# Message stage with per-half product buffers and added vector-engine waits; both scatter accumulators moved into one SBUF tensor on separate partition rows

A Trainium2 kernel in raw Bass, reviewed for correctness before it was run.

## The reference

~~~python
import numpy as np
import jax
import jax.numpy as jnp
def _softmax(x, axis=-1):
    return jax.nn.softmax(x, axis=axis)
def _gelu(x):
    return jax.nn.gelu(x, approximate=True)
def _silu(x):
    return jax.nn.silu(x)
def _sigmoid(x):
    return jax.nn.sigmoid(x)
def _layernorm(x, axis=-1, eps=1e-05):
    m = jnp.mean(x, axis=axis, keepdims=True)
    v = jnp.var(x, axis=axis, keepdims=True)
    return (x - m) / jnp.sqrt(v + eps)
def _scatter_add(tgt, idx, src, axis=0):
    return tgt.at[idx].add(src)
def _segment_sum(src, seg, n):
    return jax.ops.segment_sum(src, seg, n)
kernel_name = 'mk_gnn_preln_d2_gnn_r8_002305'
def setup_inputs(seed: int=0):
    np.random.seed(seed)
    _w = jnp.asarray
    def _rec_inputs():
        import jax
        import jax.numpy as jnp
        _gk = jax.random.key(seed)
        x = -0.0005121 + 1.001 * jax.random.normal(jax.random.fold_in(_gk, 1), (12500, 32), jnp.float32)
        src = jax.random.randint(jax.random.fold_in(_gk, 2), (200000,), 0, 12500, jnp.int32)
        dst = jax.random.randint(jax.random.fold_in(_gk, 3), (200000,), 0, 12500, jnp.int32)
        _o = jnp.argsort(dst, stable=True)
        src = src[_o]
        dst = dst[_o]
        edge_attr_32 = 0.000216709 + 1.00012 * jax.random.normal(jax.random.fold_in(_gk, 12), (200000, 32), jnp.float32)
        edge_attr_4 = 0.000714719 + 1.00021 * jax.random.normal(jax.random.fold_in(_gk, 13), (200000, 4), jnp.float32)
        return (x, src, dst, edge_attr_32, edge_attr_4)
    x, src, dst, edge_attr_32, edge_attr_4 = _rec_inputs()
    def _L0_gnn_setup():
        import jax, jax.numpy as jnp
        import numpy as np
        MUL = 8
        N_NODES = 12500
        N_EDGES = 100000
        EDGE_DIM = 32
        MLP_DIM = 64
        W_NUMEL = 4 * MUL * MUL
        ALPHA = 0.25
        C110 = 1.0 / np.sqrt(3.0)
        SI_SCALE = 1.0 / np.sqrt(MUL)
        key = jax.random.key(seed)
        ks = jax.random.split(key, 10)
        node_attr = jax.random.normal(ks[0], (N_NODES, 4 * MUL), dtype=jnp.float32)
        edge_index = jax.random.randint(ks[1], (2, N_EDGES), 0, N_NODES, dtype=jnp.int64)
        edge_sh = jax.random.normal(ks[2], (N_EDGES, 4), dtype=jnp.float32)
        edge_feat = jax.random.normal(ks[3], (N_EDGES, EDGE_DIM), dtype=jnp.float32)
        W1 = jax.random.normal(ks[4], (EDGE_DIM, MLP_DIM), dtype=jnp.float32) / np.sqrt(EDGE_DIM)
        b1 = jnp.zeros((MLP_DIM,), dtype=jnp.float32)
        W2 = jax.random.normal(ks[5], (MLP_DIM, W_NUMEL), dtype=jnp.float32) / np.sqrt(MLP_DIM)
        b2 = jnp.zeros((W_NUMEL,), dtype=jnp.float32)
        si_w0 = jax.random.normal(ks[6], (MUL, MUL), dtype=jnp.float32)
        si_w1 = jax.random.normal(ks[7], (MUL, MUL), dtype=jnp.float32)
        return {'node_attr': node_attr, 'edge_index': edge_index, 'edge_sh': edge_sh, 'edge_feat': edge_feat, 'W1': W1, 'b1': b1, 'W2': W2, 'b2': b2, 'si_w0': si_w0, 'si_w1': si_w1}
    _L0_gnn_all = _L0_gnn_setup()
    _L0_gnn_in = {k: v for k, v in _L0_gnn_all.items() if k in ('W1', 'b1', 'W2', 'b2', 'si_w0', 'si_w1')}
    del _L0_gnn_all
    def _L1_gnn_setup():
        import jax, jax.numpy as jnp
        import numpy as np
        N_NODES = 12500
        N_EDGES = 200000
        D_FEAT = 32
        key = jax.random.key(seed)
        k_feat, k_src, k_dst = jax.random.split(key, 3)
        feat = jax.random.normal(k_feat, (N_NODES, D_FEAT), dtype=jnp.float32)
        eps = jnp.zeros((1,), dtype=jnp.float32)
        edge_src = jax.random.randint(k_src, (N_EDGES,), 0, N_NODES, dtype=jnp.int32)
        edge_dst = jax.random.randint(k_dst, (N_EDGES,), 0, N_NODES, dtype=jnp.int32)
        return {'feat': feat, 'eps': eps, 'edge_src': edge_src, 'edge_dst': edge_dst}
    _L1_gnn_all = _L1_gnn_setup()
    _L1_gnn_in = {k: v for k, v in _L1_gnn_all.items() if k in ('eps',)}
    del _L1_gnn_all
    return {'x': x, 'src': src, 'dst': dst, 'edge_attr_32': edge_attr_32, 'edge_attr_4': edge_attr_4, 'L0_gnn_W1': _L0_gnn_in['W1'], 'L0_gnn_b1': _L0_gnn_in['b1'], 'L0_gnn_W2': _L0_gnn_in['W2'], 'L0_gnn_b2': _L0_gnn_in['b2'], 'L0_gnn_si_w0': _L0_gnn_in['si_w0'], 'L0_gnn_si_w1': _L0_gnn_in['si_w1'], 'L1_gnn_eps': _L1_gnn_in['eps']}
def reference(x, src, dst, edge_attr_32, edge_attr_4, L0_gnn_W1, L0_gnn_b1, L0_gnn_W2, L0_gnn_b2, L0_gnn_si_w0, L0_gnn_si_w1, L1_gnn_eps):
    import jax
    import jax.numpy as jnp
    def _L0_gnn_ref(node_attr, edge_index, edge_sh, edge_feat, W1, b1, W2, b2, si_w0, si_w1):
        import jax, jax.numpy as jnp
        import numpy as np
        MUL = 8
        N_NODES = 12500
        N_EDGES = 100000
        EDGE_DIM = 32
        MLP_DIM = 64
        W_NUMEL = 4 * MUL * MUL
        ALPHA = 0.25
        C110 = 1.0 / np.sqrt(3.0)
        SI_SCALE = 1.0 / np.sqrt(MUL)
        n = node_attr.shape[0]
        e = edge_sh.shape[0]
        h = jax.nn.relu(edge_feat @ W1 + b1)
        w = (h @ W2 + b2).reshape(e, 4, MUL, MUL)
        w_000, w_011, w_101, w_110 = (w[:, 0], w[:, 1], w[:, 2], w[:, 3])
        s = node_attr[:, :MUL]
        v = node_attr[:, MUL:].reshape(n, MUL, 3)
        src, dst = (edge_index[0], edge_index[1])
        s_e = s[src]
        v_e = v[src]
        sh0 = edge_sh[:, 0]
        sh1 = edge_sh[:, 1:4]
        m0 = ALPHA * (jnp.einsum('ei,eio->eo', s_e * sh0[:, None], w_000) + C110 * jnp.einsum('eim,em,eio->eo', v_e, sh1, w_110))
        m1 = ALPHA * (jnp.einsum('ei,em,eio->eom', s_e, sh1, w_011) + jnp.einsum('eim,eio->eom', v_e * sh0[:, None, None], w_101))
        out0 = jax.ops.segment_sum(m0, dst, num_segments=n)
        out1 = jax.ops.segment_sum(m1.reshape(e, MUL * 3), dst, num_segments=n).reshape(n, MUL, 3)
        out0 = out0 + SI_SCALE * (s @ si_w0)
        out1 = out1 + SI_SCALE * jnp.einsum('nim,io->nom', v, si_w1)
        return jnp.concatenate([out0, out1.reshape(n, MUL * 3)], axis=-1)
    def _L1_gnn_ref(feat, eps, edge_src, edge_dst):
        import jax, jax.numpy as jnp
        import numpy as np
        N_NODES = 12500
        N_EDGES = 200000
        D_FEAT = 32
        neigh = jax.ops.segment_sum(feat[edge_src], edge_dst, num_segments=feat.shape[0])
        return (1.0 + eps) * feat + neigh
    edge_index = jnp.stack([src, dst])
    h = jnp.maximum(_layernorm(x, axis=-1), 0.0)
    x = x + _L0_gnn_ref(h, edge_index, edge_attr_4, edge_attr_32, L0_gnn_W1, L0_gnn_b1, L0_gnn_W2, L0_gnn_b2, L0_gnn_si_w0, L0_gnn_si_w1)
    h = jnp.maximum(_layernorm(x, axis=-1), 0.0)
    x = x + _L1_gnn_ref(h, L1_gnn_eps, src, dst)
    return x
_drawn_inputs = setup_inputs
def setup_inputs(seed=0):
    import zlib
    import numpy as np
    out = dict(_drawn_inputs(seed))
    spreads = {'L0_gnn_b1': (0.0, 0.1), 'L0_gnn_b2': (0.0, 0.1)}
    factors = {}
    for name, (base, spread) in spreads.items():
        noise = np.random.default_rng([zlib.crc32(name.encode()), seed]).standard_normal(out[name].shape)
        drawn = base * np.exp(spread * noise) if base else spread * noise
        out[name] = jnp.asarray(drawn.astype(out[name].dtype))
    for name, factor in factors.items():
        out[name] = (out[name] * factor).astype(out[name].dtype)
    return out
~~~

## The kernel before

This version failed with a data race:

~~~text
RaceCondition: Single-core race (core 0)
WRITE(prod_bc) without proper synchronization with prior op READ(prod_bc) which is DVE instruction #40, but this WRITE is only synchronized with DVE instructions through #39.
Prior Instruction I-1569 : DVE TensorReduce wait:S[s_prod_bc]>=4 out=[dt.float32@sums_set:[[256, 128], [1, 128]]] in=[dt.float32@prod_bc_set:[[1024, 128], [8, 128], [1, 8]]] op=AluOpType.add axis=AxisListType.X  update:S[s_sum_bc]++1
Current Instruction I-1573 : DVE TensorTensor wait:S[s_w_mm]>=2 out=[dt.float32@prod_bc_set:[[1024, 128], [256, 4], [1, 64]]] in=[dt.float32@w_ps1_set+128:[[1024, 128], [256, 4], [1, 64]], dt.float32@z0_set+128:[[256, 128], [32, 4], [0, 8], [1, 8]]] op=AluOpType.mult  update:S[s_prod_bc]++1
~~~

~~~python
from contextlib import ExitStack
import numpy as np
import concourse.bass as bass
from concourse import mybir
from concourse.alu_op_type import AluOpType as ALU
F32 = mybir.dt.float32
I32 = mybir.dt.int32
ACT = mybir.ActivationFunctionType
AX = mybir.AxisListType
P = 128
N_NODES, D = 12500, 32
N_EDGES, D_EDGE, D_MLP, MUL = 200000, 32, 64, 8
SLOTS = -(-N_NODES // P)
NODES = SLOTS * P
TILES = 8
GROUP = TILES * P
QUAD = TILES // 2 * P
GROUPS = 2 * -(-N_EDGES // (2 * GROUP))
EDGES = GROUPS * GROUP
PAIRS = GROUPS // 2
WIN = P
W_NUMEL = 4 * MUL * MUL
ALPHA = 0.25
C110 = 1.0 / float(np.sqrt(3.0))
SI_SCALE = 1.0 / float(np.sqrt(MUL))
EPS = 1e-5
CHUNK = 16
CHUNKS = -(-SLOTS // CHUNK)
def build(nc, x, src, dst_groups, dst_tiles, edge_t, sh, w1, b1, w2, b2, si0, si1, eps, out):
    table_1 = nc.dram_tensor("table_1", (NODES, D), F32).ap()
    table_2 = nc.dram_tensor("table_2", (NODES, D), F32).ap()
    group_table = nc.dram_tensor("group_table", (GROUPS * 2,), I32).ap()
    ctx = ExitStack()
    with ctx:
        def sb(name, shape, dt=F32):
            return ctx.enter_context(nc.sbuf_tensor(name, shape, dt))
        def ps(name, shape):
            return ctx.enter_context(nc.psum_tensor(name, shape, F32))
        def sem(name):
            return ctx.enter_context(nc.semaphore(name))
        x_nm = sb("x_nm", [P, SLOTS, D])
        h_nm = sb("h_nm", [P, SLOTS, D])
        scratch = sb("scratch", [P, SLOTS, D])
        stat = sb("stat", [P, 4, SLOTS])
        eps_ln = sb("eps_ln", [P, 1])
        eps_gin = sb("eps_gin", [P, 1])
        one_plus_eps = sb("one_plus_eps", [P, 1])
        iota_i = sb("iota_i", [P, P], I32)
        iota = sb("iota", [P, P])
        identity = sb("identity", [P, P])
        w1_sb = sb("w1_sb", [D_EDGE, D_MLP])
        b1_sb = sb("b1_sb", [D_MLP, 1])
        w2_sb = sb("w2_sb", [D_MLP + 1, W_NUMEL])
        si_sb = sb("si_sb", [P, P])
        h_t = sb("h_t", [P, 2, P])
        dst_g = sb("dst_g", [PAIRS, 2, GROUP], I32)
        lo_hi = sb("lo_hi", [PAIRS, 2, 2])
        base_flag = sb("base_flag", [PAIRS, 2, 2], I32)
        table = sb("table", [P, GROUPS, 2], I32)
        flags = sb("flags", [1, GROUPS])
        ones_row = sb("ones_row", [1, GROUPS])
        far_upto = sb("far_upto", [1, GROUPS])
        past = sb("past", [PAIRS, 2])
        far_rounds = sb("far_rounds", [1, GROUPS], I32)
        dst_i = sb("dst_i", [P, GROUPS * TILES], I32)
        dst_loc = sb("dst_loc", [P, GROUPS * TILES])
        idx = [sb(f"idx{j}", [P, TILES], I32) for j in range(2)]
        z = [sb(f"z{j}", [P, TILES, D]) for j in range(2)]
        sh_sb = [sb(f"sh{j}", [P, TILES, 4]) for j in range(2)]
        edge_sb = [sb(f"edge{j}", [D_EDGE, GROUP]) for j in range(2)]
        hid = [sb(f"hid{q}", [D_MLP + 1, QUAD]) for q in range(2)]
        onehot = [sb(f"onehot{j}", [P, TILES, WIN]) for j in range(2)]
        msg = [sb(f"msg{j}", [P, TILES, D]) for j in range(2)]
        u = sb("u", [P, TILES, 2 * MUL])
        v_sh = sb("v_sh", [P, TILES, MUL, 3])
        prod_a = sb("prod_a", [P, 4, MUL, 2 * MUL])
        prod_bc = sb("prod_bc", [P, 4, 4, MUL, MUL])
        sums = sb("sums", [P, TILES, 4, MUL])
        p_sh = sb("p_sh", [P, TILES, 3, MUL])
        far = sb("far", [P, TILES])
        onehot_far = sb("onehot_far", [P, TILES, WIN])
        acc = [sb(f"acc{k}", [D, NODES + WIN]) for k in range(2)]
        hid_ps = [ps(f"hid_ps{q}", [P, QUAD]) for q in range(2)]
        w_ps = [ps(f"w_ps{q}", [P, 4, W_NUMEL]) for q in range(2)]
        win_ps = ps("win_ps", [P, 2, WIN])
        far_ps = ps("far_ps", [P, WIN])
        s_x = sem("s_x")
        s_weights = sem("s_weights")
        s_dst = sem("s_dst")
        s_group_out = sem("s_group_out")
        s_group_in = sem("s_group_in")
        s_si = sem("s_si")
        s_iota = sem("s_iota")
        s_iota_f = sem("s_iota_f")
        s_ident = sem("s_ident")
        s_zero = sem("s_zero")
        s_ones = sem("s_ones")
        s_lo_hi = sem("s_lo_hi")
        s_past = sem("s_past")
        s_w2 = sem("s_w2")
        s_inv = sem("s_inv")
        s_flags = sem("s_flags")
        s_eps = sem("s_eps")
        s_base = sem("s_base")
        s_tables = sem("s_tables")
        s_ln = sem("s_ln")
        s_sq = sem("s_sq")
        s_std = sem("s_std")
        s_h = sem("s_h")
        s_table = [sem("s_table1"), sem("s_table2")]
        s_ht = sem("s_ht")
        s_ht_sb = sem("s_ht_sb")
        s_si_mm = sem("s_si_mm")
        s_x1 = sem("s_x1")
        s_nm = [sem("s_nm1"), sem("s_nm2")]
        s_nm_add = [sem("s_nm_add1"), sem("s_nm_add2")]
        s_x3 = sem("s_x3")
        s_out = sem("s_out")
        s_idx = [[sem(f"s_idx{k}{j}") for j in range(2)] for k in range(2)]
        s_z = [[sem(f"s_z{k}{j}") for j in range(2)] for k in range(2)]
        s_sh = [sem(f"s_sh{j}") for j in range(2)]
        s_edge = [sem(f"s_edge{j}") for j in range(2)]
        s_hid_mm = sem("s_hid_mm")
        s_hid = sem("s_hid")
        s_w_mm = sem("s_w_mm")
        s_onehot = [sem(f"s_onehot{k}") for k in range(2)]
        s_vsh = sem("s_vsh")
        s_u = sem("s_u")
        s_prod_bc = sem("s_prod_bc")
        s_prod = sem("s_prod")
        s_sum_bc = sem("s_sum_bc")
        s_sum_a = sem("s_sum_a")
        s_q = sem("s_q")
        s_msg = sem("s_msg")
        s_win = [sem(f"s_win{k}") for k in range(2)]
        s_acc = [sem(f"s_acc{k}") for k in range(2)]
        s_started = sem("s_started")
        s_far_done = sem("s_far_done")
        s_far_dst = [sem(f"s_far_dst{k}") for k in range(2)]
        s_far_onehot = [sem(f"s_far_onehot{k}") for k in range(2)]
        s_far_win = [sem(f"s_far_win{k}") for k in range(2)]
        s_far_acc = [sem(f"s_far_acc{k}") for k in range(2)]
        block = ctx.enter_context(nc.Block())
        @block.sync
        def _(sp):
            sp.dma_start(x_nm[:, :, :], x).then_inc(s_x, 16)
            sp.dma_start(eps_gin[:, :], eps.to_broadcast([P, 1])).then_inc(s_weights, 16)
            sp.dma_start(w1_sb[:, :], w1).then_inc(s_weights, 16)
            sp.dma_start(b1_sb[:, :], b1).then_inc(s_weights, 16)
            sp.dma_start(w2_sb[0:D_MLP, :], w2).then_inc(s_weights, 16)
            sp.dma_start(w2_sb[D_MLP:D_MLP + 1, :], b2).then_inc(s_weights, 16)
            sp.dma_start(dst_g[:, :, :], dst_groups).then_inc(s_dst, 16)
            sp.dma_start(dst_i[:, :], dst_tiles).then_inc(s_dst, 16)
            sp.wait_ge(s_zero, 1)
            for b in range(P // MUL):
                sp.dma_start(si_sb[b * MUL:(b + 1) * MUL, b * MUL:(b + 1) * MUL],
                             si0 if b % 4 == 0 else si1).then_inc(s_si, 16)
            def loads(g, i, j, first):
                if not first:
                    sp.wait_ge(s_z[0][j], 16 * TILES * i)
                sp.dma_start(idx[j][:, :], src[g, :, :]).then_inc(s_idx[0][j], 16)
                if not first:
                    sp.wait_ge(s_hid_mm, 2 * g - 2)
                sp.dma_start(edge_sb[j][:, :], edge_t[g, :, :]).then_inc(s_edge[j], 16)
                if not first:
                    sp.wait_ge(s_msg, g - 1)
                sp.dma_start(sh_sb[j][:, :, :], sh[g, :, :, :]).then_inc(s_sh[j], 16)
            for j in range(2):
                loads(j, 0, j, True)
            sp.wait_ge(s_h, 1)
            sp.dma_start(table_1.rearrange("(p s) d -> p s d", s=SLOTS), h_nm[:, :, :])\
              .then_inc(s_table[0], 16)
            sp.wait_ge(s_base, 2)
            sp.dma_start(group_table.rearrange("(p n) -> p n", n=4),
                         base_flag[:, :, :].rearrange("p a b -> p (a b)")).then_inc(s_group_out, 16)
            sp.wait_ge(s_group_out, 16)
            sp.dma_start(table[:, :, :].rearrange("p a b -> p (a b)"),
                         group_table.partition_broadcast(P)).then_inc(s_group_in, 16)
            with sp.Fori(1, PAIRS) as i:
                for j in range(2):
                    loads(2 * i + j, i, j, False)
            for j in range(2):
                sp.wait_ge(s_z[0][j], 16 * TILES * PAIRS)
                sp.dma_start(idx[j][:, :], src[j, :, :]).then_inc(s_idx[1][j], 16)
            sp.wait_ge(s_h, 2)
            sp.dma_start(table_2.rearrange("(p s) d -> p s d", s=SLOTS), h_nm[:, :, :])\
              .then_inc(s_table[1], 16)
            with sp.Fori(1, PAIRS) as i:
                for j in range(2):
                    sp.wait_ge(s_z[1][j], 16 * TILES * i)
                    sp.dma_start(idx[j][:, :], src[2 * i + j, :, :]).then_inc(s_idx[1][j], 16)
            for c in range(CHUNKS):
                a, b = c * CHUNK, min((c + 1) * CHUNK, SLOTS)
                sp.wait_ge(s_nm_add[1], c + 1)
                sp.dma_start(out[:, a:b, :], x_nm[:, a:b, :]).then_inc(s_out, 16)
            sp.wait_ge(s_out, 16 * CHUNKS)
        @block.gpsimd
        def _(pool):
            pool.iota(iota_i[:, :], pattern=[[1, P]], base=0, channel_multiplier=0).then_inc(s_iota, 1)
            pool.memset(identity[:, :], 0.0).then_inc(s_ident, 1)
            pool.memset(si_sb[:, :], 0.0).then_inc(s_zero, 1)
            pool.wait_ge(s_ident, 1)
            pool.affine_select(out=identity[:, :], in_=identity[:, :], compare_op=ALU.not_equal,
                               fill=1.0, base=0, pattern=[[-1, P]], channel_multiplier=1)\
                .then_inc(s_ident, 1)
            for k in range(2):
                pool.memset(acc[k][:, :], 0.0).then_inc(s_zero, 1)
            def gather(k, table_dram, i, j):
                pool.wait_ge(s_idx[k][j], 16 * (i + 1))
                pool.sem_inc(s_started, 1)
                for t in range(TILES):
                    pool.indirect_dma_start(
                        out=z[j][:, t, :], out_offset=None, in_=table_dram,
                        in_offset=bass.IndirectOffsetOnAxis(ap=idx[j][:, t:t + 1], axis=0),
                    ).then_inc(s_z[k][j], 16)
            pool.wait_ge(s_table[0], 16)
            for j in range(2):
                gather(0, table_1, 0, j)
            with pool.Fori(1, PAIRS) as i:
                for j in range(2):
                    pool.wait_ge(s_prod, 2 * (2 * i + j) - 2)
                    gather(0, table_1, i, j)
            pool.wait_ge(s_table[1], 16)
            for j in range(2):
                gather(1, table_2, 0, j)
            with pool.Fori(1, PAIRS) as i:
                for j in range(2):
                    pool.wait_ge(s_win[1], 2 * i + j - 1)
                    gather(1, table_2, i, j)
        @block.scalar
        def _(act):
            def norm(k):
                act.wait_ge(s_ln, 3 * k + 2)
                act.activation(scratch[:, :, :], h_nm[:, :, :], ACT.Square).then_inc(s_sq, 1)
                act.wait_ge(s_ln, 3 * k + 3)
                act.wait_ge(s_eps, 1)
                act.activation(stat[:, 2, :], stat[:, 1, :], ACT.Sqrt, bias=eps_ln[:, :],
                               scale=1.0 / D).then_inc(s_std, 1)
            norm(0)
            for n in range(-(-SLOTS // 4)):
                rows = min(4, SLOTS - 4 * n) * D
                act.wait_ge(s_ht, n + 1)
                if n >= 2:
                    act.wait_ge(s_si_mm, n - 1)
                act.activation(h_t[0:rows, n % 2, :], hid_ps[n % 2][0:rows, 0:P], ACT.Copy,
                               scale=SI_SCALE).then_inc(s_ht_sb, 1)
            act.wait_ge(s_weights, 80)
            act.wait_ge(s_ones, 2)
            def hidden(g, first):
                for q in range(2):
                    act.wait_ge(s_hid_mm, 2 * g + q + 1)
                    if not first:
                        act.wait_ge(s_w_mm, 2 * g + q - 1)
                    act.activation(hid[q][0:D_MLP, :], hid_ps[q][0:D_MLP, :], ACT.Relu,
                                   bias=b1_sb[:, :]).then_inc(s_hid, 1)
            hidden(0, True)
            hidden(1, False)
            with act.Fori(1, PAIRS) as i:
                for j in range(2):
                    hidden(2 * i + j, False)
            norm(1)
        @block.tensor
        def _(pe):
            def scatter(k, gg, j, rows):
                flag = pe.value_load(table[0:1, gg, 1:2], min_val=0, max_val=1)
                with pe.If(flag):
                    done = pe.value_load(far_rounds[0:1, bass.ds(gg, 1)], min_val=0, max_val=GROUPS * SLOTS)
                    with pe.Fori(0, SLOTS) as w:
                        pe.wait_ge(s_far_onehot[k], done + w + 1)
                        pe.wait_ge(s_far_acc[k], done + w)
                        for t in range(TILES):
                            mm = pe.matmul(far_ps[0:D, :], rows[:, t, :], onehot_far[:, t, :],
                                           start=(t == 0), stop=(t == TILES - 1))
                        mm.then_inc(s_far_win[k], 1)
                for t in range(TILES):
                    mm = pe.matmul(win_ps[0:D, j, :], rows[:, t, :], onehot[j][:, t, :],
                                   start=(t == 0), stop=(t == TILES - 1))
                mm.then_inc(s_win[k], 1)
            def to_node_major(k):
                for c in range(CHUNKS):
                    if c >= 2:
                        pe.wait_ge(s_nm_add[k], c - 1)
                    nm = w_ps[c % 2][:, 0:2, :].rearrange("p a (s d) -> p (a s) d", d=D)
                    for s in range(c * CHUNK, min((c + 1) * CHUNK, SLOTS)):
                        mm = pe.matmul(nm[:, s % CHUNK, :], acc[k][:, s:NODES:SLOTS],
                                       identity[0:D, 0:D], start=True, stop=True)
                    mm.then_inc(s_nm[k], 1)
            pe.wait_ge(s_ident, 2)
            pe.wait_ge(s_h, 1)
            pe.wait_ge(s_si, 16 * (P // MUL))
            n_fours = -(-SLOTS // 4)
            def self_product(n):
                rows = min(4, SLOTS - 4 * n) * D
                c = n // 4
                nm = w_ps[c % 2][:, 0:2, :].rearrange("p a d -> p (a d)")
                pe.wait_ge(s_ht_sb, n + 1)
                if n % 4 == 0 and c >= 2:
                    pe.wait_ge(s_x1, c - 1)
                pe.matmul(nm[:, (n % 4) * P:(n % 4) * P + rows], h_t[0:rows, n % 2, :],
                          si_sb[0:rows, 0:rows], start=True, stop=True).then_inc(s_si_mm, 1)
            for n in range(n_fours):
                rows = min(4, SLOTS - 4 * n) * D
                if n >= 2:
                    pe.wait_ge(s_ht_sb, n - 1)
                pe.transpose(hid_ps[n % 2][0:rows, 0:P],
                             h_nm[:, 4 * n:4 * n + rows // D, :].rearrange("p s d -> p (s d)"),
                             identity[:, :]).then_inc(s_ht, 1)
                if n >= 1:
                    self_product(n - 1)
            self_product(n_fours - 1)
            pe.wait_ge(s_w2, 3)
            pe.wait_ge(s_weights, 80)
            def weights(g, i, j, first):
                pe.wait_ge(s_edge[j], 16 * (i + 1))
                for q in range(2):
                    if first:
                        pe.wait_ge(s_ht_sb, n_fours)
                    else:
                        pe.wait_ge(s_hid, 2 * g + q - 1)
                    pe.matmul(hid_ps[q][0:D_MLP, :], w1_sb[:, :],
                              edge_sb[j][:, q * QUAD:(q + 1) * QUAD],
                              start=True, stop=True).then_inc(s_hid_mm, 1)
                for q in range(2):
                    pe.wait_ge(s_hid, 2 * g + q + 1)
                    if first:
                        pe.wait_ge(s_x1, CHUNKS)
                    else:
                        pe.wait_ge(s_prod, 2 * g + q - 1)
                    for t in range(4):
                        mm = pe.matmul(w_ps[q][:, t, :], hid[q][:, t * P:(t + 1) * P], w2_sb[:, :],
                                       start=True, stop=True)
                    mm.then_inc(s_w_mm, 1)
            pe.wait_ge(s_tables, 2)
            weights(0, 0, 0, True)
            weights(1, 0, 1, False)
            pe.wait_ge(s_msg, 1)
            scatter(0, 0, 0, msg[0])
            with pe.Fori(1, PAIRS) as i:
                for j in range(2):
                    g = 2 * i + j
                    weights(g, i, j, False)
                    pe.wait_ge(s_msg, g)
                    scatter(0, g - 1, 1 - j, msg[1 - j])
            pe.wait_ge(s_msg, GROUPS)
            scatter(0, GROUPS - 1, 1, msg[1])
            pe.wait_ge(s_acc[0], GROUPS)
            to_node_major(0)
            def neighbours(g, i, j, first):
                pe.wait_ge(s_z[1][j], 16 * TILES * (i + 1))
                pe.wait_ge(s_onehot[1], g + 1)
                if not first:
                    pe.wait_ge(s_acc[1], g - 1)
                scatter(1, g, j, z[j])
            for j in range(2):
                neighbours(j, 0, j, True)
            with pe.Fori(1, PAIRS) as i:
                for j in range(2):
                    neighbours(2 * i + j, i, j, False)
            pe.wait_ge(s_acc[1], GROUPS)
            to_node_major(1)
        @block.vector
        def _(dve):
            def norm(k):
                dve.tensor_reduce(stat[:, 0, :], x_nm[:, :, :], AX.X, ALU.add).then_inc(s_ln, 1)
                dve.wait_ge(s_ln, 3 * k + 1)
                dve.scalar_tensor_tensor(
                    out=h_nm[:, :, :], in0=stat[:, 0, :].unsqueeze(2).broadcast_to([P, SLOTS, D]),
                    scalar=-1.0 / D, in1=x_nm[:, :, :], op0=ALU.mult, op1=ALU.add).then_inc(s_ln, 1)
                dve.wait_ge(s_sq, k + 1)
                dve.tensor_reduce(stat[:, 1, :], scratch[:, :, :], AX.X, ALU.add).then_inc(s_ln, 1)
                dve.wait_ge(s_std, k + 1)
                dve.reciprocal(stat[:, 3, :], stat[:, 2, :]).then_inc(s_inv, 1)
                dve.wait_ge(s_inv, k + 1)
                dve.scalar_tensor_tensor(
                    out=h_nm[:, :, :], in0=h_nm[:, :, :], scalar=0.0,
                    in1=stat[:, 3, :].unsqueeze(2).broadcast_to([P, SLOTS, D]),
                    op0=ALU.max, op1=ALU.mult).then_inc(s_h, 1)
            dve.memset(eps_ln[:, :], EPS).then_inc(s_eps, 1)
            dve.memset(ones_row[:, :], 1.0).then_inc(s_eps, 1)
            for q in range(2):
                dve.memset(hid[q][D_MLP:D_MLP + 1, :], 1.0).then_inc(s_ones, 1)
            dve.wait_ge(s_x, 16)
            norm(0)
            dve.wait_ge(s_dst, 32)
            dve.tensor_reduce(lo_hi[:, :, 0], dst_g[:, :, :], AX.X, ALU.min).then_inc(s_lo_hi, 1)
            dve.tensor_reduce(lo_hi[:, :, 1], dst_g[:, :, :], AX.X, ALU.max).then_inc(s_lo_hi, 1)
            dve.wait_ge(s_lo_hi, 2)
            dve.scalar_tensor_tensor(out=past[:, :], in0=lo_hi[:, :, 1], scalar=float(-WIN),
                                     in1=lo_hi[:, :, 0], op0=ALU.add, op1=ALU.subtract)\
               .then_inc(s_past, 1)
            dve.tensor_copy(base_flag[:, :, 0], lo_hi[:, :, 0]).then_inc(s_base, 1)
            dve.wait_ge(s_past, 1)
            dve.tensor_scalar(base_flag[:, :, 1], past[:, :], 0.0, None, ALU.is_ge).then_inc(s_base, 1)
            dve.wait_ge(s_weights, 80)
            part_a = w2_sb[:, 0:2 * MUL * MUL].rearrange("k (o i) -> k o i", i=2 * MUL)
            dve.tensor_scalar(part_a[:, :, MUL:], part_a[:, :, MUL:], ALPHA * C110, None, ALU.mult)\
               .then_inc(s_w2, 1)
            dve.tensor_scalar(part_a[:, :, 0:MUL], part_a[:, :, 0:MUL], ALPHA, None, ALU.mult)\
               .then_inc(s_w2, 1)
            dve.tensor_scalar(w2_sb[:, 2 * MUL * MUL:], w2_sb[:, 2 * MUL * MUL:], ALPHA, None, ALU.mult)\
               .then_inc(s_w2, 1)
            dve.tensor_scalar(one_plus_eps[:, :], eps_gin[:, :], 1.0, None, ALU.add).then_inc(s_eps, 1)
            dve.wait_ge(s_iota, 1)
            dve.tensor_copy(iota[:, :], iota_i[:, :]).then_inc(s_iota_f, 1)
            dve.wait_ge(s_group_in, 16)
            dve.tensor_tensor(dst_loc[:, :].rearrange("p (g t) -> p g t", t=TILES),
                              dst_i[:, :].rearrange("p (g t) -> p g t", t=TILES),
                              table[:, :, 0:1].broadcast_to([P, GROUPS, TILES]), ALU.subtract)\
               .then_inc(s_tables, 1)
            dve.tensor_scalar(flags[:, :], table[0:1, :, 1], float(SLOTS), None, ALU.mult)\
               .then_inc(s_flags, 1)
            dve.wait_ge(s_flags, 1)
            dve.wait_ge(s_eps, 2)
            dve.tensor_tensor_scan(far_upto[:, :], ones_row[:, :], flags[:, :], 0.0, ALU.mult, ALU.add)\
               .then_inc(s_flags, 1)
            dve.wait_ge(s_flags, 2)
            dve.tensor_tensor(far_rounds[:, :], far_upto[:, :], flags[:, :], ALU.subtract)\
               .then_inc(s_tables, 1)
            for c in range(CHUNKS):
                a, b = c * CHUNK, min((c + 1) * CHUNK, SLOTS)
                dve.wait_ge(s_si_mm, min(4 * (c + 1), -(-SLOTS // 4)))
                nm = w_ps[c % 2][:, 0:2, :].rearrange("p a (s d) -> p (a s) d", d=D)
                dve.tensor_tensor(x_nm[:, a:b, :], x_nm[:, a:b, :], nm[:, 0:b - a, :], ALU.add)\
                   .then_inc(s_x1, 1)
            dve.wait_ge(s_tables, 2)
            dve.wait_ge(s_iota_f, 1)
            dve.wait_ge(s_zero, 3)
            def one_hot(k, g, j):
                dve.tensor_tensor(
                    onehot[j][:, :, :], iota[:, :].unsqueeze(1).broadcast_to([P, TILES, WIN]),
                    dst_loc[:, bass.ds(g * TILES, TILES)].unsqueeze(2).broadcast_to([P, TILES, WIN]),
                    ALU.is_equal).then_inc(s_onehot[k], 1)
            def accumulate(k, gg, j, first):
                if not first:
                    dve.wait_ge(s_acc[k], gg)
                flag = dve.value_load(table[0:1, gg, 1:2], min_val=0, max_val=1)
                with dve.If(flag):
                    done = dve.value_load(far_rounds[0:1, bass.ds(gg, 1)], min_val=0, max_val=GROUPS * SLOTS)
                    at = bass.ds(gg * TILES, TILES)
                    dve.tensor_scalar(far[:, :], dst_loc[:, at], float(WIN), None, ALU.is_ge)\
                       .then_inc(s_far_dst[k], 1)
                    dve.drain()
                    dve.scalar_tensor_tensor(out=far[:, :], in0=dst_i[:, at], scalar=1.0,
                                             in1=far[:, :], op0=ALU.add, op1=ALU.mult)
                    dve.drain()
                    dve.tensor_scalar(far[:, :], far[:, :], -1.0, None, ALU.add)
                    with dve.Fori(0, SLOTS) as w:
                        dve.drain()
                        dve.wait_ge(s_far_win[k], done + w)
                        dve.tensor_tensor(
                            onehot_far[:, :, :], iota[:, :].unsqueeze(1).broadcast_to([P, TILES, WIN]),
                            far[:, :].unsqueeze(2).broadcast_to([P, TILES, WIN]),
                            ALU.is_equal).then_inc(s_far_onehot[k], 1)
                        dve.drain()
                        dve.tensor_scalar(far[:, :], far[:, :], float(-WIN), None, ALU.add)
                        dve.wait_ge(s_far_win[k], done + w + 1)
                        window = acc[k][:, bass.ds(w * WIN, WIN)]
                        dve.tensor_tensor(window, window, far_ps[0:D, :], ALU.add)\
                           .then_inc(s_far_acc[k], 1)
                    dve.wait_ge(s_far_acc[k], done + SLOTS)
                    dve.sem_inc(s_far_done, 1)
                dve.wait_ge(s_win[k], gg + 1)
                base = dve.value_load(table[0:1, gg, 0:1], min_val=0, max_val=NODES - 1)
                window = acc[k][:, bass.ds(base, WIN)]
                dve.tensor_tensor(window, window, win_ps[0:D, j, :], ALU.add).then_inc(s_acc[k], 1)
            def messages(g, i, j, first):
                m, zz, s = msg[j], z[j], sh_sb[j]
                if not first:
                    dve.wait_ge(s_win[0], g - 1)
                one_hot(0, g, j)
                dve.wait_ge(s_z[0][j], 16 * TILES * (i + 1))
                dve.wait_ge(s_sh[j], 16 * (i + 1))
                dve.tensor_tensor(
                    v_sh[:, :, :, :].rearrange("p t i m -> p t m i"),
                    zz[:, :, MUL:].rearrange("p t (m i) -> p t m i", m=3),
                    s[:, :, 1:4].unsqueeze(3).broadcast_to([P, TILES, 3, MUL]), ALU.mult)\
                   .then_inc(s_vsh, 1)
                dve.tensor_tensor(u[:, :, 0:MUL], zz[:, :, 0:MUL],
                                  s[:, :, 0:1].broadcast_to([P, TILES, MUL]), ALU.mult)\
                   .then_inc(s_u, 1)
                dve.wait_ge(s_vsh, g + 1)
                dve.tensor_reduce(u[:, :, MUL:], v_sh[:, :, :, :], AX.X, ALU.add).then_inc(s_u, 1)
                for q in range(2):
                    ts = slice(4 * q, 4 * q + 4)
                    dve.wait_ge(s_w_mm, 2 * g + q + 1)
                    w = w_ps[q]
                    dve.tensor_tensor(
                        prod_bc[:, :, 0, :, :],
                        w[:, :, 128:192].rearrange("p t (o i) -> p t o i", i=MUL),
                        zz[:, ts, 0:MUL].unsqueeze(2).broadcast_to([P, 4, MUL, MUL]), ALU.mult)\
                       .then_inc(s_prod_bc, 1)
                    for c in range(3):
                        dve.tensor_tensor(
                            prod_bc[:, :, 1 + c, :, :],
                            w[:, :, 192:256].rearrange("p t (o i) -> p t o i", i=MUL),
                            zz[:, ts, MUL * (1 + c):MUL * (2 + c)].unsqueeze(2)
                            .broadcast_to([P, 4, MUL, MUL]), ALU.mult).then_inc(s_prod_bc, 1)
                    dve.wait_ge(s_u, 2 * g + 2)
                    dve.tensor_tensor(
                        prod_a[:, :, :, :],
                        w[:, :, 0:128].rearrange("p t (o i) -> p t o i", i=2 * MUL),
                        u[:, ts, :].unsqueeze(2).broadcast_to([P, 4, MUL, 2 * MUL]), ALU.mult)\
                       .then_inc(s_prod, 1)
                    dve.wait_ge(s_prod_bc, 8 * g + 4 * q + 4)
                    dve.tensor_reduce(sums[:, ts, :, :].rearrange("p t c o -> p (t c o)"),
                                      prod_bc[:, :, :, :, :].rearrange("p t c o i -> p (t c o) i"),
                                      AX.X, ALU.add).then_inc(s_sum_bc, 1)
                    dve.wait_ge(s_prod, 2 * g + q + 1)
                    dve.tensor_reduce(m[:, ts, 0:MUL], prod_a[:, :, :, :], AX.X, ALU.add)\
                       .then_inc(s_sum_a, 1)
                dve.wait_ge(s_sum_bc, 2 * g + 2)
                dve.tensor_tensor(
                    m[:, :, MUL:].rearrange("p t (m o) -> p t m o", m=3), sums[:, :, 1:4, :],
                    s[:, :, 0:1].unsqueeze(3).broadcast_to([P, TILES, 3, MUL]), ALU.mult)\
                   .then_inc(s_q, 1)
                dve.tensor_tensor(
                    p_sh[:, :, :, :], sums[:, :, 0:1, :].broadcast_to([P, TILES, 3, MUL]),
                    s[:, :, 1:4].unsqueeze(3).broadcast_to([P, TILES, 3, MUL]), ALU.mult)\
                   .then_inc(s_q, 1)
                dve.wait_ge(s_q, 2 * g + 2)
                dve.wait_ge(s_sum_a, 2 * g + 2)
                dve.tensor_tensor(
                    m[:, :, MUL:], m[:, :, MUL:], p_sh[:, :, :, :].rearrange("p t m o -> p t (m o)"),
                    ALU.add).then_inc(s_msg, 1)
            messages(0, 0, 0, True)
            messages(1, 0, 1, True)
            accumulate(0, 0, 0, True)
            with dve.Fori(1, PAIRS) as i:
                for j in range(2):
                    g = 2 * i + j
                    messages(g, i, j, False)
                    accumulate(0, g - 1, 1 - j, False)
            accumulate(0, GROUPS - 1, 1, False)
            def add_chunks(k):
                for c in range(CHUNKS):
                    a, b = c * CHUNK, min((c + 1) * CHUNK, SLOTS)
                    dve.wait_ge(s_nm[k], c + 1)
                    nm = w_ps[c % 2][:, 0:2, :].rearrange("p a (s d) -> p (a s) d", d=D)
                    dve.tensor_tensor(x_nm[:, a:b, :], x_nm[:, a:b, :], nm[:, 0:b - a, :], ALU.add)\
                       .then_inc(s_nm_add[k], 1)
            add_chunks(0)
            dve.wait_ge(s_nm_add[0], CHUNKS)
            norm(1)
            dve.wait_ge(s_h, 2)
            dve.wait_ge(s_eps, 3)
            dve.scalar_tensor_tensor(out=x_nm[:, :, :], in0=h_nm[:, :, :], scalar=one_plus_eps[:, :],
                                     in1=x_nm[:, :, :], op0=ALU.mult, op1=ALU.add).then_inc(s_x3, 1)
            one_hot(1, 0, 0)
            one_hot(1, 1, 1)
            accumulate(1, 0, 0, True)
            with dve.Fori(1, PAIRS) as i:
                for j in range(2):
                    g = 2 * i + j
                    dve.wait_ge(s_win[1], g - 1)
                    one_hot(1, g, j)
                    accumulate(1, g - 1, 1 - j, False)
            accumulate(1, GROUPS - 1, 1, False)
            dve.wait_ge(s_x3, 1)
            add_chunks(1)
FEATURES = np.concatenate([np.arange(MUL), MUL + np.arange(3 * MUL).reshape(MUL, 3).T.ravel()])
def weight_order():
    cols = np.arange(W_NUMEL).reshape(4, MUL, MUL)
    w_000, w_011, w_101, w_110 = (c.T for c in cols)
    return np.concatenate([np.concatenate([w_000, w_110], axis=1).ravel(), w_011.ravel(), w_101.ravel()])
def kernel(x, src, dst, edge_attr_32, edge_attr_4, L0_gnn_W1, L0_gnn_b1, L0_gnn_W2, L0_gnn_b2,
           L0_gnn_si_w0, L0_gnn_si_w1, L1_gnn_eps):
    import concourse.bacc as bacc
    from concourse.bass_utils import run_bass_kernel_spmd
    def padded(a, n, value=0):
        a = np.asarray(a)
        out = np.full((n,) + a.shape[1:], value, a.dtype)
        out[:a.shape[0]] = a
        return out
    order = weight_order()
    dst_p = padded(dst, EDGES, NODES - 1)
    arrays = {
        "x": padded(x, NODES)[:, FEATURES].reshape(P, SLOTS, D),
        "src": padded(src, EDGES).reshape(GROUPS, P, TILES),
        "dst_groups": dst_p.reshape(PAIRS, 2, GROUP),
        "dst_tiles": dst_p.reshape(GROUPS, P, TILES).transpose(1, 0, 2).reshape(P, GROUPS * TILES),
        "edge_t": padded(edge_attr_32, EDGES).reshape(GROUPS, P, TILES, D_EDGE)
        .transpose(0, 3, 2, 1).reshape(GROUPS, D_EDGE, GROUP),
        "sh": padded(edge_attr_4, EDGES).reshape(GROUPS, P, TILES, 4),
        "w1": np.asarray(L0_gnn_W1),
        "b1": np.asarray(L0_gnn_b1).reshape(D_MLP, 1),
        "w2": np.asarray(L0_gnn_W2)[:, order],
        "b2": np.asarray(L0_gnn_b2)[order].reshape(1, W_NUMEL),
        "si0": np.asarray(L0_gnn_si_w0),
        "si1": np.asarray(L0_gnn_si_w1),
        "eps": np.asarray(L1_gnn_eps).reshape(1, 1),
    }
    nc = bacc.Bacc("TRN2", target_bir_lowering=False, num_devices=1)
    args, ins = [], {}
    for name, a in arrays.items():
        a = np.ascontiguousarray(a)
        ins[f"in_{name}"] = a
        args.append(nc.dram_tensor(f"in_{name}", a.shape, mybir.dt.from_np(a.dtype),
                                   kind="ExternalInput").ap())
    args.append(nc.dram_tensor("out_nodes", (P, SLOTS, D), F32, kind="ExternalOutput").ap())
    build(nc, *args)
    r = run_bass_kernel_spmd(nc, [ins], core_ids=[0])
    got = r.results[0]["out_nodes"].reshape(NODES, D)[:N_NODES]
    back = np.empty(D, np.int64)
    back[FEATURES] = np.arange(D)
    return np.ascontiguousarray(got[:, back])
~~~

## The change

The change removes the reported write-after-read race on `prod_bc` by giving each half `q` of a group its own `prod_a` and `prod_bc`. It also orders every reuse of `u`, `v_sh`, `sums`, `p_sh` and the product buffers with waits on the vector engine's own semaphores. All multiplies of a group into `prod_bc` and `prod_a` now run before the reductions of those buffers. To pay for the extra SBUF, the two accumulators share one 64-partition tensor, with pass `k` on rows `32k` to `32k+31` in SBUF and PSUM alike.

~~~diff
--- before.py
+++ after.py
@@ -72,15 +72,17 @@
         onehot = [sb(f"onehot{j}", [P, TILES, WIN]) for j in range(2)]
         msg = [sb(f"msg{j}", [P, TILES, D]) for j in range(2)]
         u = sb("u", [P, TILES, 2 * MUL])
         v_sh = sb("v_sh", [P, TILES, MUL, 3])
-        prod_a = sb("prod_a", [P, 4, MUL, 2 * MUL])
-        prod_bc = sb("prod_bc", [P, 4, 4, MUL, MUL])
+        prod_a = [sb(f"prod_a{q}", [P, 4, MUL, 2 * MUL]) for q in range(2)]
+        prod_bc = [sb(f"prod_bc{q}", [P, 4, 4, MUL, MUL]) for q in range(2)]
         sums = sb("sums", [P, TILES, 4, MUL])
         p_sh = sb("p_sh", [P, TILES, 3, MUL])
         far = sb("far", [P, TILES])
         onehot_far = sb("onehot_far", [P, TILES, WIN])
-        acc = [sb(f"acc{k}", [D, NODES + WIN]) for k in range(2)]
+        rows_of = [slice(k * D, (k + 1) * D) for k in range(2)]
+        acc_sb = sb("acc_sb", [2 * D, NODES + WIN])
+        acc = [acc_sb[rows_of[k], :] for k in range(2)]
         hid_ps = [ps(f"hid_ps{q}", [P, QUAD]) for q in range(2)]
         w_ps = [ps(f"w_ps{q}", [P, 4, W_NUMEL]) for q in range(2)]
         win_ps = ps("win_ps", [P, 2, WIN])
         far_ps = ps("far_ps", [P, WIN])
@@ -202,10 +204,9 @@
             pool.wait_ge(s_ident, 1)
             pool.affine_select(out=identity[:, :], in_=identity[:, :], compare_op=ALU.not_equal,
                                fill=1.0, base=0, pattern=[[-1, P]], channel_multiplier=1)\
                 .then_inc(s_ident, 1)
-            for k in range(2):
-                pool.memset(acc[k][:, :], 0.0).then_inc(s_zero, 1)
+            pool.memset(acc_sb[:, :], 0.0).then_inc(s_zero, 1)
             def gather(k, table_dram, i, j):
                 pool.wait_ge(s_idx[k][j], 16 * (i + 1))
                 pool.sem_inc(s_started, 1)
                 for t in range(TILES):
@@ -268,13 +269,13 @@
                     with pe.Fori(0, SLOTS) as w:
                         pe.wait_ge(s_far_onehot[k], done + w + 1)
                         pe.wait_ge(s_far_acc[k], done + w)
                         for t in range(TILES):
-                            mm = pe.matmul(far_ps[0:D, :], rows[:, t, :], onehot_far[:, t, :],
+                            mm = pe.matmul(far_ps[rows_of[k], :], rows[:, t, :], onehot_far[:, t, :],
                                            start=(t == 0), stop=(t == TILES - 1))
                         mm.then_inc(s_far_win[k], 1)
                 for t in range(TILES):
-                    mm = pe.matmul(win_ps[0:D, j, :], rows[:, t, :], onehot[j][:, t, :],
+                    mm = pe.matmul(win_ps[rows_of[k], j, :], rows[:, t, :], onehot[j][:, t, :],
                                    start=(t == 0), stop=(t == TILES - 1))
                 mm.then_inc(s_win[k], 1)
             def to_node_major(k):
                 for c in range(CHUNKS):
@@ -282,9 +283,9 @@
                         pe.wait_ge(s_nm_add[k], c - 1)
                     nm = w_ps[c % 2][:, 0:2, :].rearrange("p a (s d) -> p (a s) d", d=D)
                     for s in range(c * CHUNK, min((c + 1) * CHUNK, SLOTS)):
                         mm = pe.matmul(nm[:, s % CHUNK, :], acc[k][:, s:NODES:SLOTS],
-                                       identity[0:D, 0:D], start=True, stop=True)
+                                       identity[rows_of[k], rows_of[k]], start=True, stop=True)
                     mm.then_inc(s_nm[k], 1)
             pe.wait_ge(s_ident, 2)
             pe.wait_ge(s_h, 1)
             pe.wait_ge(s_si, 16 * (P // MUL))
@@ -423,9 +424,9 @@
                 dve.tensor_tensor(x_nm[:, a:b, :], x_nm[:, a:b, :], nm[:, 0:b - a, :], ALU.add)\
                    .then_inc(s_x1, 1)
             dve.wait_ge(s_tables, 2)
             dve.wait_ge(s_iota_f, 1)
-            dve.wait_ge(s_zero, 3)
+            dve.wait_ge(s_zero, 2)
             def one_hot(k, g, j):
                 dve.tensor_tensor(
                     onehot[j][:, :, :], iota[:, :].unsqueeze(1).broadcast_to([P, TILES, WIN]),
                     dst_loc[:, bass.ds(g * TILES, TILES)].unsqueeze(2).broadcast_to([P, TILES, WIN]),
@@ -454,23 +455,26 @@
                         dve.drain()
                         dve.tensor_scalar(far[:, :], far[:, :], float(-WIN), None, ALU.add)
                         dve.wait_ge(s_far_win[k], done + w + 1)
                         window = acc[k][:, bass.ds(w * WIN, WIN)]
-                        dve.tensor_tensor(window, window, far_ps[0:D, :], ALU.add)\
+                        dve.tensor_tensor(window, window, far_ps[rows_of[k], :], ALU.add)\
                            .then_inc(s_far_acc[k], 1)
                     dve.wait_ge(s_far_acc[k], done + SLOTS)
                     dve.sem_inc(s_far_done, 1)
                 dve.wait_ge(s_win[k], gg + 1)
                 base = dve.value_load(table[0:1, gg, 0:1], min_val=0, max_val=NODES - 1)
                 window = acc[k][:, bass.ds(base, WIN)]
-                dve.tensor_tensor(window, window, win_ps[0:D, j, :], ALU.add).then_inc(s_acc[k], 1)
+                dve.tensor_tensor(window, window, win_ps[rows_of[k], j, :], ALU.add).then_inc(s_acc[k], 1)
             def messages(g, i, j, first):
                 m, zz, s = msg[j], z[j], sh_sb[j]
-                if not first:
+                if not isinstance(g, int):
                     dve.wait_ge(s_win[0], g - 1)
                 one_hot(0, g, j)
                 dve.wait_ge(s_z[0][j], 16 * TILES * (i + 1))
                 dve.wait_ge(s_sh[j], 16 * (i + 1))
+                if not first:
+                    dve.wait_ge(s_u, 2 * g)
+                    dve.wait_ge(s_prod, 2 * g)
                 dve.tensor_tensor(
                     v_sh[:, :, :, :].rearrange("p t i m -> p t m i"),
                     zz[:, :, MUL:].rearrange("p t (m i) -> p t m i", m=3),
                     s[:, :, 1:4].unsqueeze(3).broadcast_to([P, TILES, 3, MUL]), ALU.mult)\
@@ -481,39 +485,49 @@
                 dve.wait_ge(s_vsh, g + 1)
                 dve.tensor_reduce(u[:, :, MUL:], v_sh[:, :, :, :], AX.X, ALU.add).then_inc(s_u, 1)
                 for q in range(2):
                     ts = slice(4 * q, 4 * q + 4)
+                    w = w_ps[q]
                     dve.wait_ge(s_w_mm, 2 * g + q + 1)
-                    w = w_ps[q]
+                    if not first:
+                        dve.wait_ge(s_sum_bc, 2 * g + q - 1)
                     dve.tensor_tensor(
-                        prod_bc[:, :, 0, :, :],
+                        prod_bc[q][:, :, 0, :, :],
                         w[:, :, 128:192].rearrange("p t (o i) -> p t o i", i=MUL),
                         zz[:, ts, 0:MUL].unsqueeze(2).broadcast_to([P, 4, MUL, MUL]), ALU.mult)\
                        .then_inc(s_prod_bc, 1)
                     for c in range(3):
                         dve.tensor_tensor(
-                            prod_bc[:, :, 1 + c, :, :],
+                            prod_bc[q][:, :, 1 + c, :, :],
                             w[:, :, 192:256].rearrange("p t (o i) -> p t o i", i=MUL),
                             zz[:, ts, MUL * (1 + c):MUL * (2 + c)].unsqueeze(2)
                             .broadcast_to([P, 4, MUL, MUL]), ALU.mult).then_inc(s_prod_bc, 1)
                     dve.wait_ge(s_u, 2 * g + 2)
+                    if not first:
+                        dve.wait_ge(s_sum_a, 2 * g + q - 1)
                     dve.tensor_tensor(
-                        prod_a[:, :, :, :],
+                        prod_a[q][:, :, :, :],
                         w[:, :, 0:128].rearrange("p t (o i) -> p t o i", i=2 * MUL),
                         u[:, ts, :].unsqueeze(2).broadcast_to([P, 4, MUL, 2 * MUL]), ALU.mult)\
                        .then_inc(s_prod, 1)
+                if not first:
+                    dve.wait_ge(s_q, 2 * g)
+                for q in range(2):
+                    ts = slice(4 * q, 4 * q + 4)
                     dve.wait_ge(s_prod_bc, 8 * g + 4 * q + 4)
                     dve.tensor_reduce(sums[:, ts, :, :].rearrange("p t c o -> p (t c o)"),
-                                      prod_bc[:, :, :, :, :].rearrange("p t c o i -> p (t c o) i"),
+                                      prod_bc[q][:, :, :, :, :].rearrange("p t c o i -> p (t c o) i"),
                                       AX.X, ALU.add).then_inc(s_sum_bc, 1)
                     dve.wait_ge(s_prod, 2 * g + q + 1)
-                    dve.tensor_reduce(m[:, ts, 0:MUL], prod_a[:, :, :, :], AX.X, ALU.add)\
+                    dve.tensor_reduce(m[:, ts, 0:MUL], prod_a[q][:, :, :, :], AX.X, ALU.add)\
                        .then_inc(s_sum_a, 1)
                 dve.wait_ge(s_sum_bc, 2 * g + 2)
                 dve.tensor_tensor(
                     m[:, :, MUL:].rearrange("p t (m o) -> p t m o", m=3), sums[:, :, 1:4, :],
                     s[:, :, 0:1].unsqueeze(3).broadcast_to([P, TILES, 3, MUL]), ALU.mult)\
                    .then_inc(s_q, 1)
+                if not first:
+                    dve.wait_ge(s_msg, g)
                 dve.tensor_tensor(
                     p_sh[:, :, :, :], sums[:, :, 0:1, :].broadcast_to([P, TILES, 3, MUL]),
                     s[:, :, 1:4].unsqueeze(3).broadcast_to([P, TILES, 3, MUL]), ALU.mult)\
                    .then_inc(s_q, 1)
@@ -522,9 +536,9 @@
                 dve.tensor_tensor(
                     m[:, :, MUL:], m[:, :, MUL:], p_sh[:, :, :, :].rearrange("p t m o -> p t (m o)"),
                     ALU.add).then_inc(s_msg, 1)
             messages(0, 0, 0, True)
-            messages(1, 0, 1, True)
+            messages(1, 0, 1, False)
             accumulate(0, 0, 0, True)
             with dve.Fori(1, PAIRS) as i:
                 for j in range(2):
                     g = 2 * i + j
~~~

## The check

The check is the build for the chip, then a run in the instruction-level simulator with its race detector on. The run must end, and the outputs must be finite and agree with the reference within bounds. The ways it can end:

A. it passes
B. a data race: two accesses to the same memory (SBUF, PSUM or DRAM) that nothing orders, a PSUM bank conflict among them
C. a semaphore race: a wait that different increments can meet, or an increment or clear that is not ordered with a wait and can change what the wait sees
D. deadlock or hang: instructions wait on each other for ever, whether the build finds the cycle, the simulator stops, or the run times out
E. NaN or inf turns up in an output or on the way
F. wrong values: finite, but they differ from the reference by more than the check allows
G. a read of memory that was never written or still holds another tile's data, or an access out of bounds
H. the build refuses the kernel: no space, an operand or instruction that the hardware rules do not allow, or a check of the builder such as low-precision accumulation
I. the chip stops the program with an error

## The review, before the run

The earlier report shows that the detector wants same-engine reuse on the vector engine ordered by a wait or an explicit drain, so every reuse on the vector engine was traced.

**Message buffers, group g, half q**
- `prod_bc[q]`: the last reader is the reduction of group g-1, which brings `s_sum_bc` to 2(g-1)+q+1. The wait `2 * g + q - 1` is exactly that.
- `prod_a[q]`: the same count holds on `s_sum_a`.
- `v_sh` and `u`: `s_u >= 2g` covers the reduction that reads `v_sh`. `s_prod >= 2g` covers both multiplies that read `u`.
- `sums`: both readers increment `s_q`, and the wait is 2g. `p_sh`: its reader is the final add, and the wait is `s_msg >= g`.
- Read-after-write: `s_prod_bc >= 8g+4q+4` matches four increments per half.
- `msg[j]` and `onehot[j]`: `s_win[0] >= g-1` means the scatter of g-2 has finished. Skipping it for integer g (0 and 1) is harmless.

**Other engines**
- Gathers into `z[j]` wait for `s_prod >= 2g-2`. All multiplies reading `z` in group g-2 still precede its last `s_prod` increment.
- `sh_sb` waits for `s_msg >= g-1`, and `edge_sb` for `s_hid_mm >= 2g-2`.
- `w_ps[q]` is rewritten only after `s_prod >= 2g+q-1`. The two halves occupy different banks.
- `s_zero` now gets two increments, both from the Pool engine, and the wait is 2.
- No cycle appears: the tensor engine issues weights(g) before scatter(g-1), while the vector engine issues messages(g) before accumulate(g-1).

**Space, shapes, values**
- One accumulator row takes 12672·4 = 50688 bytes, and the total is about 164 KB per partition.
- Windows end at 12543+128 = 12671, within 12672 columns.
- Output rows 32:64 and the operand pair `acc[1]` / `identity[32:64, 32:64]` start on legal 32-partition boundaries.
- A group of 1024 sorted edges spans about 64 nodes, so the far branch should not run. The padded last group spans about 63.
- The feature permutation, the `w2` column order and the scales agree with the reference.

**The place that deserves the least trust: `win_ps`**

It is declared `ps("win_ps", [P, 2, WIN])`, so both halves take 2·128·4 = 1024 bytes and lie in one 2 KiB bank. They are used as a double buffer. Each half is ordered correctly by itself: scatter(g-1) waits for `s_msg >= g`, which follows accumulate(g-3), the last reader of that half.

The other half is not ordered. The vector engine runs messages(1), then accumulate(0), which reads `win_ps[rows_of[0], 0, :]`. The tensor engine may start scatter(0, 1, 1, msg[1]) as soon as `s_msg >= 2`, which messages(1) raises before accumulate(0). It then writes `win_ps[rows_of[0], 1, :]`: same bank, same quadrant, with nothing between the write and the read.

The overlap is likely in time as well. weights(g) can finish while the vector engine is still in the reductions of messages(g-1), so the tensor engine sits at the `s_msg` wait. Both engines are then released together, one into eight matmuls and the other into a short read.

The second pass has the same shape. `pe.wait_ge(s_acc[1], g - 1)` lets scatter(1, g) run beside accumulate(1, g-1). Moving pass k to `rows_of[k]` separates the passes by quadrant, not the two halves within a pass.

The Trainium skill's page on PSUM says two engines must be kept apart by bank and quadrant, even at disjoint columns. The earlier run stopped in the first group's messages, so this pair was never exercised. If the detector compares PSUM accesses by bank, it should report here. If it compares bytes only, no remaining fault was found.

Chances: A 0.37, B 0.49, C 0.02, D 0.03, E 0.01, F 0.03, G 0.01, H 0.03, I 0.01.

Forecast: B

## The result

The version failed with a data race.

~~~text
PsumBankConflict: PSUM bank conflict (core 0): DVE READ(win_ps) and the earlier PE WRITE(win_ps) both use PSUM bank 6, partitions 0-31, and nothing orders them: the earlier instruction is PE instruction #93 and engine DVE is only synchronized with PE instructions through #78. Two engines may not access one 2048-byte PSUM bank within the same 32-partition quadrant at the same time, reads included and whether or not their bytes overlap (here partitions 0-31 on PE and 0-31 on DVE): the bank is one single-ported RAM per partition and the hardware does not arbitrate. On trn2 the NEFF runs to completion and NRT reports TRAINIUM_NC_ERROR_TYPE_PSUM_COLLISION (NRT_EXEC_COMPLETED_WITH_ERR, code 1004), a colliding read can return corrupted data and a colliding Activation or DVE write is mostly dropped; measured for every pairing of a PE write, an Activation read or write and a DVE read or write in one block, clean across quadrants and across banks. Order the two with a semaphore wait, or put them on different banks. (neuron-cc's scheduler fences such pairs, in a pass concourse does not run; Tile serializes the accesses to each PSUM bank.)
Prior Instruction I-887 :  PE Matmult out=[dt.float32@win_ps_set+128:[[256, 32], [1, 128]]] in=[dt.float32@onehot1_set+512:[[1024, 128], [1, 128]], dt.float32@msg1_set+128:[[256, 128], [1, 32]]] start_tensor_calc=False stop_tensor_calc=False tile_size=(128, 32) tile_position=(0, 0) 
Current Instruction I-1696 : DVE TensorTensor out=[dt.float32@acc_sb_set:R[DVE_tmp_1699][[12672, 32], [1, 128]]] in=[dt.float32@acc_sb_set:R[DVE_tmp_1699][[12672, 32], [1, 128]], dt.float32@win_ps_set:[[256, 32], [1, 128]]] op=AluOpType.add  update:S[s_acc0]++1
~~~

## The repair

A later version passed the same check. Against the failing version:

~~~diff
--- before.py
+++ after.py
@@ -84,8 +84,8 @@
         acc = [acc_sb[rows_of[k], :] for k in range(2)]
         hid_ps = [ps(f"hid_ps{q}", [P, QUAD]) for q in range(2)]
         w_ps = [ps(f"w_ps{q}", [P, 4, W_NUMEL]) for q in range(2)]
-        win_ps = ps("win_ps", [P, 2, WIN])
-        far_ps = ps("far_ps", [P, WIN])
+        win_ps = ps("win_ps", [P, 512])[:, 0:WIN]
+        far_ps = ps("far_ps", [P, 512])[:, 0:WIN]
         s_x = sem("s_x")
         s_weights = sem("s_weights")
         s_dst = sem("s_dst")
@@ -273,8 +273,9 @@
                             mm = pe.matmul(far_ps[rows_of[k], :], rows[:, t, :], onehot_far[:, t, :],
                                            start=(t == 0), stop=(t == TILES - 1))
                         mm.then_inc(s_far_win[k], 1)
+                pe.wait_ge(s_acc[k], gg)
                 for t in range(TILES):
-                    mm = pe.matmul(win_ps[rows_of[k], j, :], rows[:, t, :], onehot[j][:, t, :],
+                    mm = pe.matmul(win_ps[rows_of[k], :], rows[:, t, :], onehot[j][:, t, :],
                                    start=(t == 0), stop=(t == TILES - 1))
                 mm.then_inc(s_win[k], 1)
             def to_node_major(k):
@@ -346,17 +347,15 @@
             scatter(0, GROUPS - 1, 1, msg[1])
             pe.wait_ge(s_acc[0], GROUPS)
             to_node_major(0)
-            def neighbours(g, i, j, first):
+            def neighbours(g, i, j):
                 pe.wait_ge(s_z[1][j], 16 * TILES * (i + 1))
                 pe.wait_ge(s_onehot[1], g + 1)
-                if not first:
-                    pe.wait_ge(s_acc[1], g - 1)
                 scatter(1, g, j, z[j])
             for j in range(2):
-                neighbours(j, 0, j, True)
+                neighbours(j, 0, j)
             with pe.Fori(1, PAIRS) as i:
                 for j in range(2):
-                    neighbours(2 * i + j, i, j, False)
+                    neighbours(2 * i + j, i, j)
             pe.wait_ge(s_acc[1], GROUPS)
             to_node_major(1)
         @block.vector
@@ -463,7 +462,7 @@
                 dve.wait_ge(s_win[k], gg + 1)
                 base = dve.value_load(table[0:1, gg, 0:1], min_val=0, max_val=NODES - 1)
                 window = acc[k][:, bass.ds(base, WIN)]
-                dve.tensor_tensor(window, window, win_ps[rows_of[k], j, :], ALU.add).then_inc(s_acc[k], 1)
+                dve.tensor_tensor(window, window, win_ps[rows_of[k], :], ALU.add).then_inc(s_acc[k], 1)
             def messages(g, i, j, first):
                 m, zz, s = msg[j], z[j], sh_sb[j]
                 if not isinstance(g, int):
~~~

## Which parts matter

Each of these was run through the same check:

- the repair without its part at lines 349 to 359 (from `def neighbours(g, i, j, first):`) of the failing version: passed the check
- only the part of the repair at lines 87 to 88 (from `win_ps = ps("win_ps", [P, 2, WIN])`) of the failing version: was refused by the build ("IndexError: too many indices for AP: access pattern is 2-dimensional, but 3 were indexed /   line 614, in kernel: build(nc, *args) /   line 263, in build: @block.tensor")
- only the part of the repair at lines 276 to 277 (from `for t in range(TILES):`) of the failing version: was refused by the build ("AssertionError: matmul output free dimension mismatch: expected 128 (rhs free dimension), but got 256 /   line 615, in kernel: build(nc, *args) /   line 263, in build: @block.tensor")
- only the part of the repair at lines 466 to 466 (from `dve.tensor_tensor(window, window, win_ps[rows_of[k], j, :], ALU.add).t`) of the failing version: was refused by the build ("AssertionError: tensor_tensor free size mismatch: AP[0] has 128 elements per partition, AP[2] has 256 elements per partition /   line 614, in kernel: build(nc, *args) /   line 362, in build: @block.vector")
- the repair without its part at lines 87 to 88 (from `win_ps = ps("win_ps", [P, 2, WIN])`) of the failing version: was refused by the build ("AssertionError: matmul output free dimension mismatch: expected 128 (rhs free dimension), but got 256 /   line 613, in kernel: build(nc, *args) /   line 263, in build: @block.tensor")
- the repair without its part at lines 276 to 277 (from `for t in range(TILES):`) of the failing version: was refused by the build ("IndexError: too many indices for AP: access pattern is 2-dimensional, but 3 were indexed /   line 612, in kernel: build(nc, *args) /   line 263, in build: @block.tensor")

## Why

**The fault.** `win_ps = ps("win_ps", [P, 2, WIN])` holds two halves of 128 fp32 each, 1024 bytes per partition. The message places the tensor in PSUM bank 6, so both halves share one 2048-byte bank. The kernel uses them as a double buffer. The tensor engine fills half `j` through `win_ps[rows_of[k], j, :]`, while the vector engine may still be reading the other half. For `k = 0` both use partitions 0 to 31, one quadrant. The bytes are disjoint but the bank and quadrant are not.

**The order of events.** Counting matmuls and transposes reproduces the numbers in the message.
- The self-product phase issues 25 transposes and 25 products: 50.
- `weights(0, 0, 0, True)` and `weights(1, 0, 1, False)` issue 2 + 8 each: 70.
- `scatter(0, 0, 0, msg[0])` issues 8: 78.
- In the first loop trip, `weights(2, ...)` issues 10: 88.
- `scatter(0, 1, 1, msg[1])` then issues #89 to #96, so #93 is `t = 4`. This agrees with the offsets `onehot1_set+512` (4·128) and `msg1_set+128` (4·32).

The vector engine runs `messages(1, 0, 1, False)` and then `accumulate(0, 0, 0, True)`. That accumulate waits for `s_win[0] >= 1`, raised by #78, and reads half 0. The latest vector-engine step that the scatter of group 1 waits for is `s_msg >= 2`, which `messages(1, ...)` raises before that accumulate. No wait puts matmul #93 before or after the read, so the detector reports the pair. The count also implies that no far-branch matmul ran before this point.

The failing diff did not create this. The previous version had the same `win_ps` and, for `k = 0`, the same rows. It stopped earlier, inside the first group's messages.

**What the repair does.** `pe.wait_ge(s_acc[k], gg)` before the window matmuls makes those of scatter(gg) wait until accumulate(gg-1) has finished reading. The existing `dve.wait_ge(s_win[k], gg + 1)` orders the opposite direction. Writes and reads of `win_ps` now alternate, in both passes. This is a cure: it supplies the missing order. It closes no cycle, because accumulate(gg-1), and in the first pass messages(gg) ahead of it, need nothing from the tensor engine later than scatter(gg-1), which that engine has already issued.

With that order a second half buys nothing, so the repair drops the `j` index and makes `win_ps` one window in a 512-column allocation. The declaration, matmul and add must change shape together. Each of those parts alone, and the repair without the declaration or without the matmul part, was refused by the build over shape or indexing. Those runs show the parts depend on each other, but not which one cures.

The edit to `neighbours` has nothing to do with the cure. The repair passed without it, since the old `pe.wait_ge(s_acc[1], g - 1)` is weaker than the new wait.

**What is not settled.** The new wait with the two-half layout kept was not run. By the argument above it would remove the reported pair. Two halves in two banks were not run either. The tensors as written take 2 banks for `hid_ps` and 4 for `w_ps`, which leaves two for `win_ps` and `far_ps` together.

No run isolates the widening of `far_ps`.

The added waits on `s_u`, `s_prod`, `s_sum_bc`, `s_sum_a`, `s_q` and `s_msg` are untouched by the repair, and the version that passed contains them.

## On a chip

Yes, if the two accesses overlap in time. The Trainium skill's PSUM page says that a tensor-engine write and a vector-engine access in one bank and quadrant are not arbitrated even at disjoint columns: the run ends with status 1004 and colliding reads mostly return wrong data, which here would go into the accumulator. That they overlap on a chip was not measured; the run shows only that nothing orders them.

## The review in hindsight

The review was right in letter and in cause. The deciding step was to stop asking whether each half was safe by itself and to compute the size: "so both halves take 2·128·4 = 1024 bytes and lie in one 2 KiB bank". It then followed both engines from the same `s_msg` increment and named the exact pair later reported, scatter(0, 1, 1, msg[1]) against accumulate(0, 0, 0). It also saw that the earlier run had stopped too soon to exercise the pair.

Two things were left loose. It made the verdict hang on "If the detector compares PSUM accesses by bank", although the check's own list names a PSUM bank conflict among the data races. It also did not add `far_ps` to the bank count. No run shows that this mattered here.

## What to carry to other kernels

A double buffer in PSUM separates two engines only if its halves lie in different banks or different 32-partition quadrants, so work out from the start and the bytes of each half which 2048-byte bank it falls in. Where halves share a bank and quadrant, trace the writer of one half against the reader of the other and look for a semaphore wait between them. When a change fixes one reported race, trace the code after the old stopping point as well, since the earlier run never reached it.
